# Linear-attention block with layer norms and a ternary-weight feed-forward network

A Trainium2 kernel in raw Bass, and a series of changes to it. Each change is traced through the code, then its result is given.

The attention phase walks over batches; while one batch is computed, the sync engine loads the next into the other half of the double buffers `xc` and `xt`, each half with its own load semaphore. The tensor engine forms the products in PSUM, the scalar engine takes exponentials and rounds operands to their high parts, the vector engine does reductions and low parts, and the GPSIMD engine does subtractions, normalisation and the `pow` of the variances. Every hand-over is a semaphore, and most awaited counts grow linearly with the batch index `b`, which is a Python integer in unrolled batches and a register inside `Fori`. The feed-forward phase then reads `x1_scratch` in blocks of four token tiles, with hidden chunks passing through `a_hi` and `a_lo`. Its results leave through the two halves of `z`, whose stores are counted by one `o_out` semaphore per half.

## The inputs

The reference program's inputs, by name, type and shape:

~~~text
L0_attn_x: float32 [8, 1024, 256]
L0_attn_Wq: float32 [256, 256]
L0_attn_bq: float32 [256]
L0_attn_Wk: float32 [256, 256]
L0_attn_bk: float32 [256]
L0_attn_Wv: float32 [256, 256]
L0_attn_bv: float32 [256]
L0_attn_Wo: float32 [256, 256]
L0_attn_bo: float32 [256]
L0_attn_ln_g: float32 [256]
L0_attn_ln_b: float32 [256]
L0_ffn_ln1_g: float32 [256]
L0_ffn_ln1_b: float32 [256]
L0_ffn_w1: float32 [1024, 256]
L0_ffn_b1: float32 [1024]
L0_ffn_ln2_g: float32 [1024]
L0_ffn_ln2_b: float32 [1024]
L0_ffn_w2: float32 [256, 1024]
L0_ffn_b2: float32 [256]
~~~

## The kernel

This version passes the check below. Parts that the changes do not touch are left out, as marked.

~~~python
from contextlib import ExitStack
import numpy as np
import concourse.bass as bass
from concourse import mybir
F32 = mybir.dt.float32
F32R = mybir.dt.float32r
ALU = mybir.AluOpType
ACT = mybir.ActivationFunctionType
AX_X = mybir.AxisListType.X
P = 128
EPS = 1e-5
VEC = {}
_at = 0
for _name, _n in (("bk", 2), ("ln_g", 2), ("ln_b", 2), ("ln1_g", 2), ("ln1_b", 2),
                  ("b1", 8), ("ln2_g", 8), ("ln2_b", 8)):
    VEC[_name] = (_at, _n)
    _at += _n
NVEC = _at
ROW = {"bq": 0, "bv": 1, "bo": 2, "b2": 3}
def wait_for(eng, semaphore, count):
    if not isinstance(count, int) or count > 0:
        eng.wait_ge(semaphore, count)
def attention_phase(nc, x_tok, x_chan, wq, wk, wv, wo, vecs_d, rows_d, ident_d, mask_d, x1_scratch):
    NB, _, T, C = x_tok.shape
    N = T * P
    CH = C // P
    D = 16
    HEADS = C // D
    PAIRS = T // 2
    GROUP = 4
    NG = T // GROUP
    RW = C + P
    assert NB % 2 == 0 and CH == 2 and T == 8
    with ExitStack() as ctx:
        def sb(name, shape, dt=F32):
            return ctx.enter_context(nc.sbuf_tensor(name, shape, dt))
        def sem(name):
            return ctx.enter_context(nc.semaphore(name))
        ring = ctx.enter_context(nc.psum_tensor("ring", [P, 4, 512], F32))
        qps = ctx.enter_context(nc.psum_tensor("qps", [P, 2, 512], F32))
        stA = ctx.enter_context(nc.psum_tensor("stA", [P, 512], F32))
        stB = ctx.enter_context(nc.psum_tensor("stB", [P, 512], F32))
# ... lines 43 to 87 left out
        nhalf = sb("nhalf", [P, T])
        fence = sb("fence", [P, 1])
        xt_in = [sem(f"xt_in{n}") for n in range(2)]
        xc_in = [sem(f"xc_in{n}") for n in range(2)]
        w_in = sem("w_in")
        v_in = sem("v_in")
        consts, half_ok = sem("consts"), sem("half_ok")
        w_scaled = sem("w_scaled")
        w_split_hi = sem("w_split_hi")
        w_split = sem("w_split")
        rows_mm = sem("rows_mm")
        rows_ok = sem("rows_ok")
        xc_hi_ok, xc_lo_ok = sem("xc_hi_ok"), sem("xc_lo_ok")
# ... lines 101 to 115 left out
        Z_CREDIT = T
        def vec(name, c):
            return vecs[:, VEC[name][0] + c:VEC[name][0] + c + 1]
        def s_cols(c):
            return (0, P) if c == 0 else (C, RW)
        def m_cols(c):
            return (P, RW) if c == 0 else (0, C)
        def split3(a_hi, a_lo, b_hi, b_lo):
            return ((a_hi, b_hi), (a_lo, b_hi), (a_hi, b_lo))
        def batches(eng, body):
            for par in range(2):
                body(par, 0, par, True)
            with eng.Fori(1, NB // 2 - 1) as i:
                for par in range(2):
                    body(2 * i + par, i, par, True)
            for par in range(2):
                body(NB - 2 + par, NB // 2 - 1, par, par == 0)
        def nxt(i, par):
            return (i, 1) if par == 0 else (i + 1, 0)
        block = ctx.enter_context(nc.Block())
        @block.sync
        def _(sp):
            sp.dma_start(w_raw[:, 0], wq).then_inc(w_in, 16)
            sp.dma_start(vecs[:], vecs_d).then_inc(v_in, 16)
            sp.dma_start(rows[:], rows_d).then_inc(v_in, 16)
            sp.dma_start(xc[:, 0], x_chan[0]).then_inc(xc_in[0], 16)
            for n, w in ((1, wk), (2, wv), (3, wo)):
                sp.dma_start(w_raw[:, n], w).then_inc(w_in, 16)
            sp.dma_start(ident[:], ident_d).then_inc(v_in, 16)
            sp.dma_start(mask[:], mask_d).then_inc(v_in, 16)
            sp.dma_start(xt[:, 0], x_tok[0]).then_inc(xt_in[0], 16)
            def step(b, i, par, has_next):
                if has_next:
                    ni, npar = nxt(i, par)
                    nb = b + 1 if isinstance(b, int) else sp.snap(b + 1)
                    wait_for(sp, xc_lo_ok, b)
                    sp.dma_start(xc[:, npar], x_chan[bass.ds(nb, 1)].rearrange("o p c n -> (o p) c n")
                                 ).then_inc(xc_in[npar], 16)
                    sp.wait_ge(z_ok, Z_CREDIT + T * b)
                    sp.dma_start(xt[:, npar], x_tok[bass.ds(nb, 1)].rearrange("o p t c -> (o p) t c")
                                 ).then_inc(xt_in[npar], 16)
                for g in range(NG):
                    sp.wait_ge(x1_ok, T * b + GROUP * (g + 1))
                    sp.dma_start(x1_scratch[bass.ds(b, 1), :, g * GROUP:(g + 1) * GROUP].rearrange(
                        "o p t c -> (o p) t c"), z[:, g * GROUP:(g + 1) * GROUP]).then_inc(x1_out, 16)
            batches(sp, step)
            sp.wait_ge(x1_out, 16 * NG * NB)
        @block.gpsimd
        def _(pool):
            nc.gpsimd.memset(nhalf[:], -0.5).then_inc(half_ok, 1)
            def chan_lo(b, par, n):
                pool.wait_ge(xc_in[par], 16 * n)
                pool.wait_ge(xc_hi_ok, b + 1)
                nc.gpsimd.tensor_tensor(xc_lo[:], xc[:, par], xc_hi[:].bitcast(F32), ALU.subtract
                                        ).then_inc(xc_lo_ok, 1)
            def tok_lo(b, par, n):
                pool.wait_ge(xt_in[par], 16 * n)
                pool.wait_ge(xt_hi_ok, b + 1)
                nc.gpsimd.tensor_tensor(xt_lo[:], xt[:, par], xt_hi[:].bitcast(F32), ALU.subtract
                                        ).then_inc(xt_lo_ok, 1)
            def tok_c(b, par):
                pool.wait_ge(xt_lo_ok, b + 1)
                if isinstance(b, int) and b == 0:
                    pool.wait_ge(rows_ok, 2)
                nc.gpsimd.tensor_tensor(xt[:, par], xt[:, par],
                                        c_row[:].rearrange("p (o c) -> p o c", o=1).to_broadcast([P, T, C]),
                                        ALU.add).then_inc(xt_c_ok, 1)
            def q_normalise(b, g):
                pool.wait_ge(q_inv, NG * b + g + 1)
                v = qw[:, g * GROUP:(g + 1) * GROUP].rearrange("p t (h d) -> p (t h) d", d=D)
                nc.gpsimd.tensor_tensor(
                    v, v, qinv[:, g].rearrange("p (h o) -> p h o", o=1).to_broadcast([P, GROUP * HEADS, D]),
                    ALU.mult).then_inc(q_norm, 1)
            def rstd(out, var, ready, n, done, g):
                pool.wait_ge(ready, n)
                gs = slice(g * GROUP, (g + 1) * GROUP)
                nc.gpsimd.tensor_tensor(out[:, gs], var[:, gs], nhalf[:, gs], ALU.pow).then_inc(done, 1)
            pool.wait_ge(half_ok, 1)
            chan_lo(0, 0, 1)
            tok_lo(0, 0, 1)
            tok_c(0, 0)
            for g in range(NG):
                q_normalise(0, g)
            def step(b, i, par, has_next):
                ni, npar = nxt(i, par)
                if has_next:
                    pool.wait_ge(k_mm, CH * (b + 1))
                    chan_lo(b + 1, npar, ni + 1)
                    pool.wait_ge(xe_mm, b + 1)
                    tok_lo(b + 1, npar, ni + 1)
                rstd(rsA, veA, a_eps, NG * b + 1, a_rstd, 0)
                if has_next:
                    q_normalise(b + 1, 0)
                rstd(rsZ, veZ, z_eps, NG * b + 1, z_rstd, 0)
                if has_next:
                    tok_c(b + 1, npar)
                rstd(rsA, veA, a_eps, NG * b + 2, a_rstd, 1)
                rstd(rsZ, veZ, z_eps, NG * b + 2, z_rstd, 1)
                if has_next:
                    q_normalise(b + 1, 1)
            batches(pool, step)
        @block.scalar
        def _(act):
            def chan_hi(b, par, n):
                act.wait_ge(xc_in[par], 16 * n)
                nc.scalar.copy(xc_hi[:], xc[:, par]).then_inc(xc_hi_ok, 1)
            def tok_hi(b, par, n):
                act.wait_ge(xt_in[par], 16 * n)
                nc.scalar.copy(xt_hi[:], xt[:, par]).then_inc(xt_hi_ok, 1)
            def q_exponent(b, g):
                act.wait_ge(q_sub, PAIRS * b + 2 * (g + 1))
                v = qw[:, g * GROUP:(g + 1) * GROUP]
                nc.scalar.activation(v, v, ACT.Exp).then_inc(q_exp, 1)
            chan_hi(0, 0, 1)
            tok_hi(0, 0, 1)
            for g in range(NG):
                q_exponent(0, g)
            def step(b, i, par, has_next):
                ni, npar = nxt(i, par)
                for c in range(CH):
                    act.wait_ge(k_bias, CH * b + c + 1)
                    wait_for(act, et_tr, PAIRS * b)
                    wait_for(act, e_inv, CH * b)
                    nc.scalar.activation(ek[:, c], ring[:, 2 * c:2 * c + 2].rearrange("p a n -> p (a n)"),
                                         ACT.Exp, bias=kbias[:, c:c + 1], accum_out=esum[:, c:c + 1]
                                         ).then_inc(k_exp, 1)
                if has_next:
                    chan_hi(b + 1, npar, ni + 1)
                wait_for(act, ap_mm, T * b)
                for n in range(PAIRS):
                    act.wait_ge(pt_tr, PAIRS * b + n + 1)
                    c, g = n // NG, n % NG
                    nc.scalar.copy(pt_hi[:, c, g * 512:(g + 1) * 512], ring[:, n]).then_inc(pt_hi_ok, 1)
                wait_for(act, xe_mm, b)
                for n in range(PAIRS):
                    act.wait_ge(et_tr, PAIRS * b + n + 1)
                    nc.scalar.copy(et_hi[:, 2 * n:2 * n + 2].rearrange("p t c -> p (t c)"), ring[:, n]
                                   ).then_inc(et_hi_ok, 1)
                act.wait_ge(xe_mm, b + 1)
                wait_for(act, s_mm, b)
                nc.scalar.copy(xe_hi[:].rearrange("p a c -> p (a c)"), stA[:]).then_inc(xe_hi_ok, 1)
                act.wait_ge(st_tr, b + 1)
                wait_for(act, m_mm, b)
                nc.scalar.copy(st_hi[:].rearrange("p a c -> p (a c)"), stA[:, 0:C]).then_inc(st_hi_ok, 1)
                act.wait_ge(m_cent, CH * (b + 1))
                nc.scalar.copy(r_hi[:], r_f[:]).then_inc(r_hi_ok, 1)
                if has_next:
                    tok_hi(b + 1, npar, ni + 1)
                    q_exponent(b + 1, 0)
                for g in range(NG):
                    act.wait_ge(z_nmr, NG * b + g + 1)
                    act.wait_ge(z_rstd, NG * b + g + 1)
                    for t in range(g * GROUP, (g + 1) * GROUP):
                        nc.scalar.activation(z[:, t], z[:, t], ACT.Identity, bias=nmr[:, t:t + 1],
                                             scale=rsZ[:, t:t + 1]).then_inc(x1_ok, 1)
                    if g == 0 and has_next:
                        q_exponent(b + 1, 1)
            batches(act, step)
        @block.vector
        def _(dve):
            nc.vector.memset(ones[:], 1.0).then_inc(consts, 1)
            nc.vector.memset(part[:].bitcast(F32), 1.0 / P).then_inc(consts, 1)
            nc.vector.memset(veZ[:], 1.0).then_inc(z_ok, Z_CREDIT)
            def split_lo(out, full, hi):
                return nc.vector.tensor_tensor(out, full, hi.bitcast(F32), ALU.subtract)
# ... lines 281 to 300 left out
            def q_centre(b, v):
                dve.wait_ge(q_mm, PAIRS * b + v + 1)
                src = qps[:, v % 2].rearrange("p (h d) -> p h d", d=D)
                nc.vector.tensor_reduce(qmx[:, v % 2], src, AX_X, ALU.max).then_inc(q_max, 1)
                dve.wait_ge(q_max, PAIRS * b + v + 1)
                nc.vector.tensor_tensor(
                    qw[:, 2 * v:2 * v + 2].rearrange("p t (h d) -> p (t h) d", d=D), src,
                    qmx[:, v % 2].rearrange("p (h o) -> p h o", o=1).to_broadcast([P, 2 * HEADS, D]),
                    ALU.subtract).then_inc(q_sub, 1)
            def q_denominator(b, g):
                dve.wait_ge(q_exp, NG * b + g + 1)
                nc.vector.tensor_reduce(qsum[:, g], qw[:, g * GROUP:(g + 1) * GROUP].rearrange(
                    "p t (h d) -> p (t h) d", d=D), AX_X, ALU.add).then_inc(q_sum, 1)
                dve.wait_ge(q_sum, NG * b + g + 1)
                nc.vector.reciprocal(qinv[:, g], qsum[:, g]).then_inc(q_inv, 1)
            for v in range(PAIRS):
                q_centre(0, v)
            for g in range(NG):
                q_denominator(0, g)
            def step(b, i, par, has_next):
                for c in range(CH):
                    dve.wait_ge(k_mm, CH * b + c + 1)
                    wait_for(dve, k_exp, CH * b)
                    nc.vector.tensor_reduce(kmx[:, c:c + 1], ring[:, 2 * c:2 * c + 2].rearrange(
                        "p a n -> p (a n)"), AX_X, ALU.max).then_inc(k_max, 1)
                    dve.wait_ge(k_max, CH * b + c + 1)
                    nc.vector.tensor_tensor(kbm[:, c:c + 1], kmx[:, c:c + 1], vec("bk", c), ALU.add
                                            ).then_inc(k_maxb, 1)
                    dve.wait_ge(k_maxb, CH * b + c + 1)
                    nc.vector.tensor_tensor(kbias[:, c:c + 1], vec("bk", c), kbm[:, c:c + 1], ALU.subtract
                                            ).then_inc(k_bias, 1)
                for n in range(PAIRS):
                    dve.wait_ge(pt_hi_ok, PAIRS * b + n + 1)
                    c, g = n // NG, n % NG
                    seg = slice(g * 512, (g + 1) * 512)
                    split_lo(pt_lo[:, c, seg], ring[:, n], pt_hi[:, c, seg]).then_inc(pt_lo_ok, 1)
                for c in range(CH):
                    dve.wait_ge(k_exp, CH * b + c + 1)
                    nc.vector.reciprocal(einv[:, c:c + 1], esum[:, c:c + 1]).then_inc(e_inv, 1)
                for n in range(PAIRS):
                    dve.wait_ge(et_hi_ok, PAIRS * b + n + 1)
                    split_lo(et_lo[:, 2 * n:2 * n + 2].rearrange("p t c -> p (t c)"), ring[:, n],
                             et_hi[:, 2 * n:2 * n + 2].rearrange("p t c -> p (t c)")).then_inc(et_lo_ok, 1)
# ... lines 344 to 346 left out
                if has_next:
                    q_centre(b + 1, 0)
                dve.wait_ge(s_mm, b + 1)
                dve.wait_ge(e_inv, CH * (b + 1))
                for c in range(CH):
                    nc.vector.scalar_tensor_tensor(
                        out=s_f[:, c], in0=stB[:, c * C + c * P:c * C + (c + 1) * P], scalar=einv[:, c:c + 1],
                        in1=rows[:, ROW["bv"], c * P:(c + 1) * P], op0=ALU.mult, op1=ALU.add).then_inc(s_norm, 1)
                dve.wait_ge(s_norm, CH * (b + 1))
                wait_for(dve, r_lo_ok, b)
                for c in range(CH):
                    s0, s1 = s_cols(c)
                    nc.vector.tensor_tensor(r_f[:, c, s0:s1], s_f[:, c], mask[:], ALU.mult).then_inc(s_mask, 1)
                dve.wait_ge(s_mask, CH * (b + 1))
                for c in range(CH):
                    s0, s1 = s_cols(c)
                    nc.vector.tensor_reduce(srow[:, c:c + 1], r_f[:, c, s0:s1], AX_X, ALU.add).then_inc(s_sum, 1)
                dve.wait_ge(s_sum, CH * (b + 1))
                nc.vector.tensor_scalar(nmean[:], srow[:], -1.0 / C, None, ALU.mult).then_inc(s_mean, 1)
                if has_next:
                    q_centre(b + 1, 1)
                dve.wait_ge(st_hi_ok, b + 1)
                split_lo(st_lo[:].rearrange("p a c -> p (a c)"), stA[:, 0:C],
                         st_hi[:].rearrange("p a c -> p (a c)")).then_inc(st_lo_ok, 1)
                dve.wait_ge(m_mm, b + 1)
                dve.wait_ge(s_mean, b + 1)
                for c in range(CH):
                    m0, m1 = m_cols(c)
                    nc.vector.scalar_tensor_tensor(
                        out=r_f[:, c, m0:m1], in0=u_row[:], scalar=nmean[:, c:c + 1],
                        in1=stB[:, c * C:(c + 1) * C], op0=ALU.mult, op1=ALU.add).then_inc(m_cent, 1)
                dve.wait_ge(r_hi_ok, b + 1)
                split_lo(r_lo[:], r_f[:], r_hi[:]).then_inc(r_lo_ok, 1)
# ... lines 380 to 382 left out
                for g in range(NG):
                    ts = range(g * GROUP, (g + 1) * GROUP)
                    gs = slice(g * GROUP, (g + 1) * GROUP)
                    for t in ts:
                        dve.wait_ge(ap_mm, T * b + t + 1)
                        nc.vector.bn_stats(bnA[:, t], ring[:, t % 4].rearrange("p (a c) -> p a c", c=P)[:, 0:4:3]
                                           ).then_inc(a_stat, 1)
# ... lines 390 to 393 left out
                    dve.wait_ge(a_var, T * b + GROUP * (g + 1))
                    nc.vector.tensor_scalar(veA[:, gs], mvA[:, gs, 1], EPS, None, ALU.add).then_inc(a_eps, 1)
                    if g == 0 and has_next:
                        q_centre(b + 1, 3)
                    dve.wait_ge(a_rstd, NG * b + g + 1)
                    dve.wait_ge(xt_c_ok, b + 1)
                    wait_for(dve, x1_out, 16 * NG * b)
                    for t in ts:
                        nc.vector.scalar_tensor_tensor(
                            out=z[:, t], in0=ring[:, t % 4, P:P + C], scalar=rsA[:, t:t + 1],
                            in1=xt[:, par, t], op0=ALU.mult, op1=ALU.add).then_inc(z_ok, 1)
                    for t in ts:
                        dve.wait_ge(z_ok, Z_CREDIT + T * b + t + 1)
# ... lines 407 to 411 left out
                    dve.wait_ge(z_var, T * b + GROUP * (g + 1))
                    nc.vector.tensor_scalar(veZ[:, gs], mvZ[:, gs, 1], EPS, None, ALU.add).then_inc(z_eps, 1)
                    dve.wait_ge(z_rstd, NG * b + g + 1)
                    nc.vector.scalar_tensor_tensor(
                        out=nmr[:, gs], in0=mvZ[:, gs, 0], scalar=-1.0, in1=rsZ[:, gs],
                        op0=ALU.mult, op1=ALU.mult).then_inc(z_nmr, 1)
                if has_next:
                    q_denominator(b + 1, 1)
            batches(dve, step)
        @block.tensor
        def _(pe):
            pe.wait_ge(consts, 2)
            pe.wait_ge(w_scaled, 2 * CH)
            pe.wait_ge(v_in, 64)
            for dst, src in ((stA, w_raw[:, 3]), (stB, lnb_wo[:])):
                for c in range(CH):
                    last = nc.tensor.matmul(dst[:, 0:C], ones[:], src[:, c], start=(c == 0), stop=(c == CH - 1))
            last.then_inc(rows_mm, 1)
            pe.wait_ge(w_split, 2)
            def q_product(b, v):
                pe.wait_ge(xc_hi_ok, b + 1)
                pe.wait_ge(xc_lo_ok, b + 1)
                if True:
                    wait_for(pe, q_sub, PAIRS * b + v - 1)
                for h in range(2):
                    t = 2 * v + h
                    out = qps[:, v % 2, h * C:(h + 1) * C]
                    nc.tensor.matmul(out, part[:], bq_hi[:], start=(h == 0), stop=False, skip_group_check=True)
                    nc.tensor.matmul(out, part[:], bq_lo[:], start=False, stop=False, skip_group_check=True)
                    for c in range(CH):
                        ts = slice(t * P, (t + 1) * P)
                        for k, (a, w) in enumerate(split3(xc_hi[:, c, ts], xc_lo[:, c, ts],
                                                          w_hi[:, 0, c], w_lo[:, 0, c])):
                            last = nc.tensor.matmul(out, a, w, start=False, stop=(c == CH - 1 and k == 2),
                                                    skip_group_check=True)
                last.then_inc(q_mm, 1)
            for v in range(PAIRS):
                q_product(0, v)
            def step(b, i, par, has_next):
# ... lines 451 to 469 left out
                def state_product(n):
                    pe.wait_ge(et_lo_ok, PAIRS * b + n + 1)
                    for t in (2 * n, 2 * n + 1):
                        for a in range(CH):
                            as_ = slice(a * P, (a + 1) * P)
                            for k, (x, e) in enumerate(split3(xt_hi[:, t, as_], xt_lo[:, t, as_],
                                                              et_hi[:, t], et_lo[:, t])):
                                last = nc.tensor.matmul(
                                    stA[:, a * C:(a + 1) * C], x, e, start=(t == 0 and a == 0 and k == 0),
                                    stop=(t == T - 1 and k == 2), skip_group_check=True)
                    return last
                for n in range(PAIRS):
                    pe.wait_ge(pt_lo_ok, PAIRS * b + n + 1)
                    for h in range(2):
                        for c in range(CH):
                            t = 2 * n + h
                            last = nc.tensor.transpose(ring[:, n, h * C + c * P:h * C + (c + 1) * P],
                                                       ek[:, c, t * P:(t + 1) * P], ident[:])
                    last.then_inc(et_tr, 1)
                    if n == 0:
                        pe.wait_ge(xt_lo_ok, b + 1)
                        wait_for(pe, st_lo_ok, b)
                    if n >= 1:
                        state_product(n - 1)
                state_product(PAIRS - 1).then_inc(xe_mm, 1)
                if has_next:
                    q_product(b + 1, 0)
                pe.wait_ge(xe_lo_ok, b + 1)
                wait_for(pe, m_cent, CH * b)
                for d in range(CH):
                    for a in range(CH):
                        ds = slice(d * P, (d + 1) * P)
                        for k, (l, r) in enumerate(split3(xe_hi[:, a, ds], xe_lo[:, a, ds],
                                                          w_hi[:, 2, a], w_lo[:, 2, a])):
                            last = nc.tensor.matmul(stB[:, d * C:(d + 1) * C], l, r,
                                                    start=(d == 0 and a == 0 and k == 0),
                                                    stop=(a == CH - 1 and k == 2), skip_group_check=True)
                last.then_inc(s_mm, 1)
                if has_next:
                    q_product(b + 1, 1)
# ... lines 510 to 513 left out
                last.then_inc(st_tr, 1)
                pe.wait_ge(st_lo_ok, b + 1)
                for c in range(CH):
                    for k, (l, r) in enumerate(split3(st_hi[:, c], st_lo[:, c], w_hi[:, 3, c], w_lo[:, 3, c])):
# ... lines 518 to 538 left out
def feed_forward_phase(nc, x1_scratch, w1, w2, vecs_d, rows_d, ident_d, out):
    NB, _, T, C = x1_scratch.shape
    CH = C // P
    F = w1.shape[2]
    FC = F // P
    TB = 4
    TOK = TB * P
    NK = NB * T // TB
    DEPTH = 4
    LAG = 3
    POOL_SQ = 3
    assert NK % 2 == 0 and T == 2 * TB
    with ExitStack() as ctx:
        def sb(name, shape, dt=F32):
            return ctx.enter_context(nc.sbuf_tensor("ff_" + name, shape, dt))
        def sem(name):
            return ctx.enter_context(nc.semaphore("ff_" + name))
        hps = ctx.enter_context(nc.psum_tensor("hps", [P, 2, TOK], F32))
        tps = ctx.enter_context(nc.psum_tensor("tps", [P, 2, TOK], F32))
        yps = ctx.enter_context(nc.psum_tensor("yps", [P, 2, TB, C], F32))
# ... lines 559 to 591 left out
        rsH = sb("rsH", [P, TB])
        gain = sb("gain", [P, TB])
        yc = sb("yc", [P, TB, C])
        nhalf = sb("nhalf", [P, TB])
        fence = sb("fence", [P, 1])
        x1_in = [sem(f"x1_in{n}") for n in range(2)]
        w_in, v_in, consts, half_ok = sem("w_in"), sem("v_in"), sem("consts"), sem("half_ok")
        w_abs, w_sum, w_mean, w_scale, w_step = (sem(s) for s in ("w_abs", "w_sum", "w_mean", "w_scale", "w_step"))
        w_neg, w_pos, w_tern, w_sc2 = (sem(s) for s in ("w_neg", "w_pos", "w_tern", "w_sc2"))
        fold_mm, fold_t, fold_ok = sem("fold_mm"), sem("fold_t"), sem("fold_ok")
        n_stat, n_var, n_eps, n_rstd, n_ok = (sem(s) for s in ("n_stat", "n_var", "n_eps", "n_rstd", "n_ok"))
        x1c_ok = sem("x1c_ok")
        ht_tr, ht_hi_ok, ht_lo_ok = (sem(s) for s in ("ht_tr", "ht_hi_ok", "ht_lo_ok"))
        h_mm, gelu_ok, hi_ok, lo_ok, sq_ok = (sem(s) for s in ("h_mm", "gelu_ok", "hi_ok", "lo_ok", "sq_ok"))
        y_mm = sem("y_mm")
        sum_g, sum_p, sum_q = sem("sum_g"), sem("sum_p"), sem("sum_q")
        r_tr, r_sum, r_mean, r_sq, r_var, r_eps, r_rstd, r_gain = (
            sem(s) for s in ("r_tr", "r_sum", "r_mean", "r_sq", "r_var", "r_eps", "r_rstd", "r_gain"))
        yc_ok, z_ok, z_stat, z_var, z_eps, z_rstd, z_nmr, o_ok = (
            sem(s) for s in ("yc_ok", "z_ok", "z_stat", "z_var", "z_eps", "z_rstd", "z_nmr", "o_ok"))
        o_out = [sem(f"o_out{n}") for n in range(2)]
        Q_ADDS = FC - POOL_SQ
        P_ADDS = POOL_SQ - 1
        def vec(name, c):
            return vecs[:, VEC[name][0] + c:VEC[name][0] + c + 1]
        def blocks(eng, body):
            for par in range(2):
                body(par, 0, par, par == 0, False)
            with eng.Fori(1, NK // 2 - 1) as i:
                for par in range(2):
                    body(2 * i + par, i, par, False, False)
            for par in range(2):
                body(NK - 2 + par, NK // 2 - 1, par, False, par == 1)
        block = ctx.enter_context(nc.Block())
        @block.sync
        def _(sp):
            sp.dma_start(w1f[:], w1).then_inc(w_in, 16)
            sp.dma_start(w2f[:], w2).then_inc(w_in, 16)
            sp.dma_start(x1[:, 0], x1_scratch[0, :, 0:TB]).then_inc(x1_in[0], 16)
            sp.dma_start(vecs[:], vecs_d).then_inc(v_in, 16)
            sp.dma_start(rows[:], rows_d).then_inc(v_in, 16)
            sp.dma_start(ident[:], ident_d).then_inc(v_in, 16)
            def step(k, i, par, first, last):
                if not last:
                    if not first:
                        sp.wait_ge(n_ok, TB * k)
                        sp.wait_ge(x1c_ok, k)
                    src = x1_scratch[bass.ds(i, 1), :, TB:T] if par == 0 else x1_scratch[bass.ds(i + 1, 1), :, 0:TB]
                    sp.dma_start(x1[:, 1 - par], src.rearrange("o p t c -> (o p) t c")).then_inc(x1_in[1 - par], 16)
                if not first:
                    store(sp, k - 1, i if par == 1 else i - 1, 1 - par)
            def store(sp, k, i, par):
                dst = out.rearrange("b p t c -> (b p) t c")[bass.ds(i * P, P), par * TB:(par + 1) * TB]
                sp.wait_ge(o_ok, TB * (k + 1))
                sp.dma_start(dst, z[:, par]).then_inc(o_out[par], 16)
            blocks(sp, step)
            store(sp, NK - 1, NK // 2 - 1, 1)
            for par in range(2):
                sp.wait_ge(o_out[par], 8 * NK)
        @block.gpsimd
        def _(pool):
            nc.gpsimd.memset(nhalf[:], -0.5).then_inc(half_ok, 1)
            pool.wait_ge(half_ok, 1)
            def pow_half(o, v, ready, n, done):
                pool.wait_ge(ready, n)
                nc.gpsimd.tensor_tensor(o[:], v[:], nhalf[:], ALU.pow).then_inc(done, 1)
            def keep_residual(k, par, n):
                pool.wait_ge(x1_in[par], 16 * n)
                if isinstance(k, int) and k == 0:
                    pool.wait_ge(fold_ok, 3)
                if not (isinstance(k, int) and k < 2):
                    pool.wait_ge(z_ok, TB * (k - 1))
                nc.gpsimd.tensor_tensor(x1c[:, par], x1[:, par],
                                        c_row[:].rearrange("p (o c) -> p o c", o=1).to_broadcast([P, TB, C]),
                                        ALU.add).then_inc(x1c_ok, 1)
            pow_half(rs1, ve1, n_eps, 1, n_rstd)
            def step(k, i, par, first, last):
                keep_residual(k, par, i + 1)
                if not first:
                    tail_rstd(k - 1, 0)
                for m in range(1, FC):
                    pool.wait_ge(gelu_ok, FC * k + m + 1)
                    if m > 1:
                        pool.wait_ge(sum_g, (FC - 1) * k + m - 1)
                    elif not (isinstance(k, int) and k < 2):
                        pool.wait_ge(r_tr, k - 1)
                    a = gel[:, 0] if m == 1 else acc[:, par, 0]
                    nc.gpsimd.tensor_tensor(acc[:, par, 0], a, gel[:, m], ALU.add).then_inc(sum_g, 1)
                    if 1 <= m < POOL_SQ:
                        pool.wait_ge(sq_ok, FC * k + m + 1)
                        if m > 1:
                            pool.wait_ge(sum_p, P_ADDS * k + m - 1)
                        elif not first:
                            pool.wait_ge(sum_q, Q_ADDS * k)
                        a = sq[:, 0] if m == 1 else accp[:]
                        nc.gpsimd.tensor_tensor(accp[:], a, sq[:, m], ALU.add).then_inc(sum_p, 1)
                    if m == 3 and not first:
                        tail_rstd(k - 1, 1)
                    if m == 5 and not last:
                        pow_half(rs1, ve1, n_eps, k + 2, n_rstd)
            def tail_rstd(k, part):
                if part == 0:
                    return
                pow_half(rsH, var, r_eps, k + 1, r_rstd)
                pow_half(rsZ, veZ, z_eps, k + 1, z_rstd)
            blocks(pool, step)
            tail_rstd(NK - 1, 1)
        @block.scalar
        def _(act):
            def ht_high(k, par):
                for c in range(CH):
                    act.wait_ge(ht_tr, CH * k + c + 1)
                    nc.scalar.activation(ht_hi[:, par, c], tps[:, c], ACT.Copy, scale=vec("ln1_g", c)
                                         ).then_inc(ht_hi_ok, 1)
            def normalise_out(k, par):
                act.wait_ge(z_nmr, k + 1)
                for t in range(TB):
                    nc.scalar.activation(z[:, par, t], z[:, par, t], ACT.Identity, bias=nmr[:, t:t + 1],
                                         scale=rsZ[:, t:t + 1]).then_inc(o_ok, 1)
            act.wait_ge(v_in, 48)
            ht_high(0, 0)
            act.wait_ge(w_step, 1)
            act.wait_ge(fold_ok, 1)
            def step(k, i, par, first, last):
                for m in range(FC):
                    act.wait_ge(h_mm, FC * k + m + 1)
                    if not first:
                        act.wait_ge(lo_ok, FC * (k - 1) + m + 1)
                        if m < FC and m >= 1:
                            act.wait_ge(sum_g, (FC - 1) * (k - 1) + m)
                        else:
                            act.wait_ge(sum_g, (FC - 1) * (k - 1) + 1)
                    nc.scalar.activation(gel[:, m], hps[:, m % 2], ACT.Gelu, bias=bias1[:, m:m + 1],
                                         scale=wstep[:, 0:1]).then_inc(gelu_ok, 1)
                    act.wait_ge(gelu_ok, FC * k + m + 1)
                    n = m - DEPTH
                    if n >= 0 or not first:
                        act.wait_ge(y_mm, FC * k + n + 1)
                    nc.scalar.activation(a_hi[:, m % DEPTH], gel[:, m], ACT.Copy, scale=vec("ln2_g", m)
                                         ).then_inc(hi_ok, 1)
                    if not first:
                        act.wait_ge(sum_q, Q_ADDS * k)
                        act.wait_ge(sum_p, P_ADDS * k)
                    nc.scalar.activation(sq[:, m], gel[:, m], ACT.Square).then_inc(sq_ok, 1)
                    if m == 6 and not last:
                        ht_high(k + 1, 1 - par)
                    if m == 5 and not first:
                        normalise_out(k - 1, 1 - par)
            blocks(act, step)
            normalise_out(NK - 1, 1)
        @block.vector
        def _(dve):
# ... lines 744 to 782 left out
            def norm_stats(k, par, n):
                dve.wait_ge(x1_in[par], 16 * n)
                for t in range(TB):
                    nc.vector.bn_stats(bn1[:, t], x1[:, par, t]).then_inc(n_stat, 1)
                dve.wait_ge(n_stat, TB * (k + 1))
                nc.vector.memset(fence[:], 0.0)
                for t in range(TB):
                    nc.vector.bn_aggr(mv1[:, t], bn1[:, t]).then_inc(n_var, 1)
                dve.wait_ge(n_var, TB * (k + 1))
                nc.vector.tensor_scalar(ve1[:], mv1[:, :, 1], EPS, None, ALU.add).then_inc(n_eps, 1)
            def norm_apply(k, par):
                dve.wait_ge(n_rstd, k + 1)
                if not (isinstance(k, int) and k == 0):
                    dve.wait_ge(ht_tr, CH * k)
                for t in range(TB):
                    nc.vector.tensor_scalar(xn[:, t], x1[:, par, t], mv1[:, t, 0:1], rs1[:, t:t + 1],
                                            ALU.subtract, ALU.mult).then_inc(n_ok, 1)
# ... lines 800 to 805 left out
            def hidden_stats(k):
                dve.wait_ge(r_tr, k + 1)
                nc.vector.tensor_reduce(sums[:], tps[:].rearrange("p a (t n) -> p (a t) n", n=P), AX_X, ALU.add
                                        ).then_inc(r_sum, 1)
                dve.wait_ge(r_sum, k + 1)
                nc.vector.tensor_scalar(nmu[:], sums[:, 0:TB], -1.0 / F, None, ALU.mult).then_inc(r_mean, 1)
                dve.wait_ge(r_mean, k + 1)
                nc.vector.tensor_tensor(msq[:], nmu[:], nmu[:], ALU.mult).then_inc(r_sq, 1)
                dve.wait_ge(r_sq, k + 1)
                nc.vector.scalar_tensor_tensor(out=var[:], in0=sums[:, TB:2 * TB], scalar=1.0 / F, in1=msq[:],
                                               op0=ALU.mult, op1=ALU.subtract).then_inc(r_var, 1)
                dve.wait_ge(r_var, k + 1)
                nc.vector.tensor_scalar(var[:], var[:], 0.0, EPS, ALU.max, ALU.add).then_inc(r_eps, 1)
            def centre_y(k, par):
                dve.wait_ge(y_mm, FC * (k + 1))
                for t in range(TB):
                    nc.vector.scalar_tensor_tensor(
                        out=yc[:, t], in0=u_row[:], scalar=nmu[:, t:t + 1], in1=yps[:, par, t],
                        op0=ALU.mult, op1=ALU.add).then_inc(yc_ok, 1)
            def residual(k, par, uses):
                dve.wait_ge(r_rstd, k + 1)
                nc.vector.tensor_scalar(gain[:], rsH[:], wstep[:, 1:2], None, ALU.mult).then_inc(r_gain, 1)
                dve.wait_ge(r_gain, k + 1)
                dve.wait_ge(yc_ok, TB * (k + 1))
                dve.wait_ge(x1c_ok, k + 1)
                if not (isinstance(uses, int) and uses == 0):
                    dve.wait_ge(o_out[par], 16 * uses)
                for t in range(TB):
                    nc.vector.scalar_tensor_tensor(
                        out=z[:, par, t], in0=yc[:, t], scalar=gain[:, t:t + 1], in1=x1c[:, par, t],
                        op0=ALU.mult, op1=ALU.add).then_inc(z_ok, 1)
                for t in range(TB):
                    dve.wait_ge(z_ok, TB * k + t + 1)
                    nc.vector.bn_stats(bnZ[:, t], z[:, par, t]).then_inc(z_stat, 1)
                dve.wait_ge(z_stat, TB * (k + 1))
                nc.vector.memset(fence[:], 0.0)
                for t in range(TB):
                    nc.vector.bn_aggr(mvZ[:, t], bnZ[:, t]).then_inc(z_var, 1)
                dve.wait_ge(z_var, TB * (k + 1))
                nc.vector.tensor_scalar(veZ[:], mvZ[:, :, 1], EPS, None, ALU.add).then_inc(z_eps, 1)
            def out_bias(k):
                dve.wait_ge(z_rstd, k + 1)
                if not (isinstance(k, int) and k == 0):
                    dve.wait_ge(o_ok, TB * k)
                nc.vector.scalar_tensor_tensor(out=nmr[:], in0=mvZ[:, :, 0], scalar=-1.0, in1=rsZ[:],
                                               op0=ALU.mult, op1=ALU.mult).then_inc(z_nmr, 1)
# ... lines 852 to 854 left out
            def step(k, i, par, first, last):
                ni = i if par == 0 else i + 1
                for m in range(FC):
                    dve.wait_ge(hi_ok, FC * k + m + 1)
                    nc.vector.scalar_tensor_tensor(
                        out=a_lo[:, m % DEPTH], in0=gel[:, m], scalar=vec("ln2_g", m),
                        in1=a_hi[:, m % DEPTH].bitcast(F32), op0=ALU.mult, op1=ALU.subtract).then_inc(lo_ok, 1)
                    if m > POOL_SQ:
                        j = m - POOL_SQ
                        dve.wait_ge(sq_ok, FC * k + m + 1)
                        if j > 1:
                            dve.wait_ge(sum_q, Q_ADDS * k + j - 1)
                        a = sq[:, POOL_SQ] if j == 1 else acc[:, par, 1]
                        nc.vector.tensor_tensor(acc[:, par, 1], a, sq[:, m], ALU.add).then_inc(sum_q, 1)
                    if m == 0 and not last:
                        norm_stats(k + 1, 1 - par, ni + 1)
                    if m == 3 and not first:
                        hidden_stats(k - 1)
                        centre_y(k - 1, 1 - par)
                        residual(k - 1, 1 - par, i if par == 1 else i - 1)
                        out_bias(k - 1)
                    if m == 5 and not last:
                        norm_apply(k + 1, 1 - par)
                    if m == 6 and not last:
                        ht_low(k + 1, 1 - par)
                dve.wait_ge(sum_q, Q_ADDS * (k + 1) - 1)
                dve.wait_ge(sum_p, P_ADDS * (k + 1))
                nc.vector.tensor_tensor(acc[:, par, 1], acc[:, par, 1], accp[:], ALU.add).then_inc(sum_q, 1)
            blocks(dve, step)
            hidden_stats(NK - 1)
            centre_y(NK - 1, 1)
            residual(NK - 1, 1, NK // 2 - 1)
            out_bias(NK - 1)
        @block.tensor
        def _(pe):
            pe.wait_ge(consts, 1)
            pe.wait_ge(w_abs, 2)
            nc.tensor.matmul(hps[:, 0, 0:2], ones[:], wabs[:], start=True, stop=True).then_inc(w_sum, 1)
            pe.wait_ge(w_tern, 2)
            pe.wait_ge(v_in, 48)
            for m in range(FC):
                for c in range(CH):
# ... lines 897 to 957 left out
_INS = ["x_tok", "x_chan", "wq", "wk", "wv", "wo", "w1", "w2", "vecs", "rows", "ident", "mask"]
def program(nc, a, out):
    NB, _, T, C = a["x_tok"].shape
    x1 = nc.dram_tensor("x1_scratch", (NB, P, T, C), F32, kind="Internal").ap()
# ... lines 962 to 964 left out
def kernel(**inputs):
# ... lines 966 to 969 left out
    B, N, C = x.shape
    T = N // P
    x_tok = x.reshape(B, P, T, C)
    def kxn(w):
        wt = w.T
        return np.ascontiguousarray(wt.reshape(wt.shape[0] // P, P, wt.shape[1]).transpose(1, 0, 2))
    def col(v):
        return v.reshape(-1, P).T
# ... lines 978 to 993 left out
    a = {n: nc.dram_tensor(f"in_{n}_dram", arrays[f"in_{n}_dram"].shape, F32, kind="ExternalInput").ap()
         for n in _INS}
    out = nc.dram_tensor("out_0_dram", (B, P, T, C), F32, kind="ExternalOutput").ap()
# ... lines 997 to 1000 left out
~~~

## The check

Each version is built for the chip and then run in the instruction-level simulator with its race detector on. The run must end, and the outputs must be finite and agree with the reference within bounds. A version can fail by a data race (a PSUM bank conflict among them), a semaphore race, a deadlock, NaN or inf, wrong values, a read of memory that it has not written, or a refusal by the build. The simulator fills memory that was never written with NaN and refuses most reads of bytes that still belong to an earlier tile.

## Change 1, to the kernel above

~~~diff
--- before.py
+++ after.py
@@ -17,9 +17,6 @@
     _at += _n
 NVEC = _at
 ROW = {"bq": 0, "bv": 1, "bo": 2, "b2": 3}
-def wait_for(eng, semaphore, count):
-    if not isinstance(count, int) or count > 0:
-        eng.wait_ge(semaphore, count)
 def attention_phase(nc, x_tok, x_chan, wq, wk, wv, wo, vecs_d, rows_d, ident_d, mask_d, x1_scratch):
     NB, _, T, C = x_tok.shape
     N = T * P
@@ -148,7 +145,7 @@
                 if has_next:
                     ni, npar = nxt(i, par)
                     nb = b + 1 if isinstance(b, int) else sp.snap(b + 1)
-                    wait_for(sp, xc_lo_ok, b)
+                    sp.wait_ge(xc_lo_ok, b)
                     sp.dma_start(xc[:, npar], x_chan[bass.ds(nb, 1)].rearrange("o p c n -> (o p) c n")
                                  ).then_inc(xc_in[npar], 16)
                     sp.wait_ge(z_ok, Z_CREDIT + T * b)
@@ -234,28 +231,28 @@
                 ni, npar = nxt(i, par)
                 for c in range(CH):
                     act.wait_ge(k_bias, CH * b + c + 1)
-                    wait_for(act, et_tr, PAIRS * b)
-                    wait_for(act, e_inv, CH * b)
+                    act.wait_ge(et_tr, PAIRS * b)
+                    act.wait_ge(e_inv, CH * b)
                     nc.scalar.activation(ek[:, c], ring[:, 2 * c:2 * c + 2].rearrange("p a n -> p (a n)"),
                                          ACT.Exp, bias=kbias[:, c:c + 1], accum_out=esum[:, c:c + 1]
                                          ).then_inc(k_exp, 1)
                 if has_next:
                     chan_hi(b + 1, npar, ni + 1)
-                wait_for(act, ap_mm, T * b)
+                act.wait_ge(ap_mm, T * b)
                 for n in range(PAIRS):
                     act.wait_ge(pt_tr, PAIRS * b + n + 1)
                     c, g = n // NG, n % NG
                     nc.scalar.copy(pt_hi[:, c, g * 512:(g + 1) * 512], ring[:, n]).then_inc(pt_hi_ok, 1)
-                wait_for(act, xe_mm, b)
+                act.wait_ge(xe_mm, b)
                 for n in range(PAIRS):
                     act.wait_ge(et_tr, PAIRS * b + n + 1)
                     nc.scalar.copy(et_hi[:, 2 * n:2 * n + 2].rearrange("p t c -> p (t c)"), ring[:, n]
                                    ).then_inc(et_hi_ok, 1)
                 act.wait_ge(xe_mm, b + 1)
-                wait_for(act, s_mm, b)
+                act.wait_ge(s_mm, b)
                 nc.scalar.copy(xe_hi[:].rearrange("p a c -> p (a c)"), stA[:]).then_inc(xe_hi_ok, 1)
                 act.wait_ge(st_tr, b + 1)
-                wait_for(act, m_mm, b)
+                act.wait_ge(m_mm, b)
                 nc.scalar.copy(st_hi[:].rearrange("p a c -> p (a c)"), stA[:, 0:C]).then_inc(st_hi_ok, 1)
                 act.wait_ge(m_cent, CH * (b + 1))
                 nc.scalar.copy(r_hi[:], r_f[:]).then_inc(r_hi_ok, 1)
@@ -320,7 +317,7 @@
             def step(b, i, par, has_next):
                 for c in range(CH):
                     dve.wait_ge(k_mm, CH * b + c + 1)
-                    wait_for(dve, k_exp, CH * b)
+                    dve.wait_ge(k_exp, CH * b)
                     nc.vector.tensor_reduce(kmx[:, c:c + 1], ring[:, 2 * c:2 * c + 2].rearrange(
                         "p a n -> p (a n)"), AX_X, ALU.max).then_inc(k_max, 1)
                     dve.wait_ge(k_max, CH * b + c + 1)
@@ -353,7 +350,7 @@
                         out=s_f[:, c], in0=stB[:, c * C + c * P:c * C + (c + 1) * P], scalar=einv[:, c:c + 1],
                         in1=rows[:, ROW["bv"], c * P:(c + 1) * P], op0=ALU.mult, op1=ALU.add).then_inc(s_norm, 1)
                 dve.wait_ge(s_norm, CH * (b + 1))
-                wait_for(dve, r_lo_ok, b)
+                dve.wait_ge(r_lo_ok, b)
                 for c in range(CH):
                     s0, s1 = s_cols(c)
                     nc.vector.tensor_tensor(r_f[:, c, s0:s1], s_f[:, c], mask[:], ALU.mult).then_inc(s_mask, 1)
@@ -397,7 +394,7 @@
                         q_centre(b + 1, 3)
                     dve.wait_ge(a_rstd, NG * b + g + 1)
                     dve.wait_ge(xt_c_ok, b + 1)
-                    wait_for(dve, x1_out, 16 * NG * b)
+                    dve.wait_ge(x1_out, 16 * NG * b)
                     for t in ts:
                         nc.vector.scalar_tensor_tensor(
                             out=z[:, t], in0=ring[:, t % 4, P:P + C], scalar=rsA[:, t:t + 1],
@@ -431,8 +428,8 @@
             def q_product(b, v):
                 pe.wait_ge(xc_hi_ok, b + 1)
                 pe.wait_ge(xc_lo_ok, b + 1)
-                if True:
-                    wait_for(pe, q_sub, PAIRS * b + v - 1)
+                if not (isinstance(b, int) and PAIRS * b + v - 1 <= 0):
+                    pe.wait_ge(q_sub, PAIRS * b + v - 1)
                 for h in range(2):
                     t = 2 * v + h
                     out = qps[:, v % 2, h * C:(h + 1) * C]
@@ -488,14 +485,14 @@
                     last.then_inc(et_tr, 1)
                     if n == 0:
                         pe.wait_ge(xt_lo_ok, b + 1)
-                        wait_for(pe, st_lo_ok, b)
+                        pe.wait_ge(st_lo_ok, b)
                     if n >= 1:
                         state_product(n - 1)
                 state_product(PAIRS - 1).then_inc(xe_mm, 1)
                 if has_next:
                     q_product(b + 1, 0)
                 pe.wait_ge(xe_lo_ok, b + 1)
-                wait_for(pe, m_cent, CH * b)
+                pe.wait_ge(m_cent, CH * b)
                 for d in range(CH):
                     for a in range(CH):
                         ds = slice(d * P, (d + 1) * P)
~~~

The change deletes `wait_for`, turns its calls into plain `wait_ge` calls that are also emitted with a count of 0 in the first batch, and gives `q_product` its own guard. Two things are to be checked: whether a `wait_ge` with count 0 builds and passes at once in batch 0, and whether the guard on `q_sub` in `q_product` keeps every non-positive count from being emitted.

In the first unrolled pass `b` is the integer 0, so `act.wait_ge(et_tr, PAIRS * b)`, `act.wait_ge(e_inv, CH * b)`, `dve.wait_ge(r_lo_ok, b)` and `pe.wait_ge(m_cent, CH * b)` all ask for 0. A semaphore counts up from 0, so a comparison with 0 holds on the untouched counter and no engine stops. The feed-forward phase already contains a wait whose count, held in a register, is 0 at run time: `dve.wait_ge(o_out[par], 16 * uses)` has `uses` equal to `i - 1`, which is 0 on its loop's first trip. Batch 0 has no predecessor to protect. From `b` = 1 on, the helper emitted these very waits.

In `q_product`, `PAIRS` is 4. The calls `q_product(0, v)` give counts -1, 0, 1 and 2; the guard drops the first two and keeps 1 and 2, exactly where `qps[:, v % 2]` is reused. Inside `step` the argument is `b + 1`: integer 1 gives at least 4 + 0 - 1 = 3, and registers, starting at `b` = 2, give at least 11. No count of 0 or less is emitted there.

Verdict: it passes the check.

Result: the version passed the check.

## Change 2, to the kernel above

~~~diff
--- before.py
+++ after.py
@@ -123,9 +123,7 @@
         def split3(a_hi, a_lo, b_hi, b_lo):
             return ((a_hi, b_hi), (a_lo, b_hi), (a_hi, b_lo))
         def batches(eng, body):
-            for par in range(2):
-                body(par, 0, par, True)
-            with eng.Fori(1, NB // 2 - 1) as i:
+            with eng.Fori(0, NB // 2 - 1) as i:
                 for par in range(2):
                     body(2 * i + par, i, par, True)
             for par in range(2):
@@ -148,7 +146,7 @@
                 if has_next:
                     ni, npar = nxt(i, par)
                     nb = b + 1 if isinstance(b, int) else sp.snap(b + 1)
-                    wait_for(sp, xc_lo_ok, b)
+                    sp.wait_ge(xc_lo_ok, b)
                     sp.dma_start(xc[:, npar], x_chan[bass.ds(nb, 1)].rearrange("o p c n -> (o p) c n")
                                  ).then_inc(xc_in[npar], 16)
                     sp.wait_ge(z_ok, Z_CREDIT + T * b)
@@ -234,14 +232,14 @@
                 ni, npar = nxt(i, par)
                 for c in range(CH):
                     act.wait_ge(k_bias, CH * b + c + 1)
-                    wait_for(act, et_tr, PAIRS * b)
-                    wait_for(act, e_inv, CH * b)
+                    act.wait_ge(et_tr, PAIRS * b)
+                    act.wait_ge(e_inv, CH * b)
                     nc.scalar.activation(ek[:, c], ring[:, 2 * c:2 * c + 2].rearrange("p a n -> p (a n)"),
                                          ACT.Exp, bias=kbias[:, c:c + 1], accum_out=esum[:, c:c + 1]
                                          ).then_inc(k_exp, 1)
                 if has_next:
                     chan_hi(b + 1, npar, ni + 1)
-                wait_for(act, ap_mm, T * b)
+                act.wait_ge(ap_mm, T * b)
                 for n in range(PAIRS):
                     act.wait_ge(pt_tr, PAIRS * b + n + 1)
                     c, g = n // NG, n % NG
@@ -488,14 +486,14 @@
                     last.then_inc(et_tr, 1)
                     if n == 0:
                         pe.wait_ge(xt_lo_ok, b + 1)
-                        wait_for(pe, st_lo_ok, b)
+                        pe.wait_ge(st_lo_ok, b)
                     if n >= 1:
                         state_product(n - 1)
                 state_product(PAIRS - 1).then_inc(xe_mm, 1)
                 if has_next:
                     q_product(b + 1, 0)
                 pe.wait_ge(xe_lo_ok, b + 1)
-                wait_for(pe, m_cent, CH * b)
+                pe.wait_ge(m_cent, CH * b)
                 for d in range(CH):
                     for a in range(CH):
                         ds = slice(d * P, (d + 1) * P)
~~~

The change drops the unrolled first pair from `batches`, starts its `Fori` at 0, and turns several `wait_for` calls into plain `wait_ge`. Two things are to be checked: whether every wait whose register count is 0 in the first pass is met without a prior increment, and whether all work that depends on `b` being the integer 0, such as the `rows_ok` wait in `tok_c`, is still emitted.

On the loop's first trip `i` is 0, and `b = 2 * i + par` is a register worth 0 for `par` 0. The plain waits `sp.wait_ge(xc_lo_ok, b)` and `act.wait_ge(et_tr, PAIRS * b)` then compare with 0. The remaining `wait_for` calls see a non-integer count, so they emit waits as well, such as the one on `xe_mm` with `b`. Semaphores start at 0, so each is met with no increment. `sp.wait_ge(z_ok, Z_CREDIT + T * b)` asks for 8, which the `veZ` memset supplies in one increment of `Z_CREDIT`. `q_product(b + 1, v)` waits for at least 4 - 1 = 3, never a negative value.

The test `isinstance(b, int) and b == 0` in `tok_c` is reached by `tok_c(0, 0)`, which stands before `batches(pool, step)`; its `rows_ok` wait is still emitted, ahead of all later Pool work. Calls in `step` pass `b + 1`, which is never 0. `chan_hi(0, 0, 1)`, `q_centre(0, v)` and `q_product(0, v)` stand outside the loop too. For a register, `nb` comes from `sp.snap(b + 1)`.

Verdict: it passes the check.

Result: the version passed the check.

## Change 3, on top of change 1

~~~diff
--- before.py
+++ after.py
@@ -17,6 +17,9 @@
     _at += _n
 NVEC = _at
 ROW = {"bq": 0, "bv": 1, "bo": 2, "b2": 3}
+def wait_for(eng, semaphore, count):
+    if not isinstance(count, int) or count > 0:
+        eng.wait_ge(semaphore, count)
 def attention_phase(nc, x_tok, x_chan, wq, wk, wv, wo, vecs_d, rows_d, ident_d, mask_d, x1_scratch):
     NB, _, T, C = x_tok.shape
     N = T * P
@@ -120,9 +123,7 @@
         def split3(a_hi, a_lo, b_hi, b_lo):
             return ((a_hi, b_hi), (a_lo, b_hi), (a_hi, b_lo))
         def batches(eng, body):
-            for par in range(2):
-                body(par, 0, par, True)
-            with eng.Fori(1, NB // 2 - 1) as i:
+            with eng.Fori(0, NB // 2 - 1) as i:
                 for par in range(2):
                     body(2 * i + par, i, par, True)
             for par in range(2):
~~~

The change starts the `Fori` in `batches` at 0 in place of the unrolled first pair, and adds back a `wait_for` helper that no printed line calls. Two things are to be checked: whether the loop and the tail together run each batch exactly once with right buffers and counts, and whether the zero-count waits in `step` hold back nothing when `b` is a register.

`eng.Fori(0, NB // 2 - 1)` gives `i` from 0 to `NB // 2 - 2`, since the tail takes `i` = `NB // 2 - 1` itself. With `par` 0 and 1 the loop covers batches 0 to `NB - 3`, and the tail covers `NB - 2` and `NB - 1`: each once. `nxt(0, 0)` is (0, 1), so batch 1 uses buffer 1 and waits for 16 on `xc_in[1]`. `nxt(0, 1)` is (1, 0), so batch 2 uses buffer 0 and waits for 32, the first 16 having come from the load of batch 0 before the loop. Buffers and counts agree.

On the first trip, with `par` 0, `b` is a register worth 0, so `act.wait_ge(xe_mm, b)`, `dve.wait_ge(k_exp, CH * b)` and `dve.wait_ge(x1_out, 16 * NG * b)` compare with 0, which a counter starting at 0 meets. `sp.wait_ge(z_ok, Z_CREDIT + T * b)` asks for 8, given by the `veZ` memset. `q_product(b + 1, v)` asks for at least 3. The negative count belongs to `q_product(0, 0)`, where an integer triggers the guard. The helper is only a Python definition and emits nothing.

Verdict: it passes the check.

Result: the version passed the check.

## Change 4, on top of change 3

~~~diff
--- before.py
+++ after.py
@@ -17,9 +17,6 @@
     _at += _n
 NVEC = _at
 ROW = {"bq": 0, "bv": 1, "bo": 2, "b2": 3}
-def wait_for(eng, semaphore, count):
-    if not isinstance(count, int) or count > 0:
-        eng.wait_ge(semaphore, count)
 def attention_phase(nc, x_tok, x_chan, wq, wk, wv, wo, vecs_d, rows_d, ident_d, mask_d, x1_scratch):
     NB, _, T, C = x_tok.shape
     N = T * P
@@ -607,7 +604,7 @@
             sem(s) for s in ("r_tr", "r_sum", "r_mean", "r_sq", "r_var", "r_eps", "r_rstd", "r_gain"))
         yc_ok, z_ok, z_stat, z_var, z_eps, z_rstd, z_nmr, o_ok = (
             sem(s) for s in ("yc_ok", "z_ok", "z_stat", "z_var", "z_eps", "z_rstd", "z_nmr", "o_ok"))
-        o_out = [sem(f"o_out{n}") for n in range(2)]
+        o_out = sem("o_out")
         Q_ADDS = FC - POOL_SQ
         P_ADDS = POOL_SQ - 1
         def vec(name, c):
@@ -641,11 +638,10 @@
             def store(sp, k, i, par):
                 dst = out.rearrange("b p t c -> (b p) t c")[bass.ds(i * P, P), par * TB:(par + 1) * TB]
                 sp.wait_ge(o_ok, TB * (k + 1))
-                sp.dma_start(dst, z[:, par]).then_inc(o_out[par], 16)
+                sp.dma_start(dst, z[:, par]).then_inc(o_out, 16)
             blocks(sp, step)
             store(sp, NK - 1, NK // 2 - 1, 1)
-            for par in range(2):
-                sp.wait_ge(o_out[par], 8 * NK)
+            sp.wait_ge(o_out, 16 * NK)
         @block.gpsimd
         def _(pool):
             nc.gpsimd.memset(nhalf[:], -0.5).then_inc(half_ok, 1)
@@ -820,14 +816,14 @@
                     nc.vector.scalar_tensor_tensor(
                         out=yc[:, t], in0=u_row[:], scalar=nmu[:, t:t + 1], in1=yps[:, par, t],
                         op0=ALU.mult, op1=ALU.add).then_inc(yc_ok, 1)
-            def residual(k, par, uses):
+            def residual(k, par):
                 dve.wait_ge(r_rstd, k + 1)
                 nc.vector.tensor_scalar(gain[:], rsH[:], wstep[:, 1:2], None, ALU.mult).then_inc(r_gain, 1)
                 dve.wait_ge(r_gain, k + 1)
                 dve.wait_ge(yc_ok, TB * (k + 1))
                 dve.wait_ge(x1c_ok, k + 1)
-                if not (isinstance(uses, int) and uses == 0):
-                    dve.wait_ge(o_out[par], 16 * uses)
+                if not (isinstance(k, int) and k < 2):
+                    dve.wait_ge(o_out, 16 * (k - 1))
                 for t in range(TB):
                     nc.vector.scalar_tensor_tensor(
                         out=z[:, par, t], in0=yc[:, t], scalar=gain[:, t:t + 1], in1=x1c[:, par, t],
@@ -869,7 +865,7 @@
                     if m == 3 and not first:
                         hidden_stats(k - 1)
                         centre_y(k - 1, 1 - par)
-                        residual(k - 1, 1 - par, i if par == 1 else i - 1)
+                        residual(k - 1, 1 - par)
                         out_bias(k - 1)
                     if m == 5 and not last:
                         norm_apply(k + 1, 1 - par)
@@ -881,7 +877,7 @@
             blocks(dve, step)
             hidden_stats(NK - 1)
             centre_y(NK - 1, 1)
-            residual(NK - 1, 1, NK // 2 - 1)
+            residual(NK - 1, 1)
             out_bias(NK - 1)
         @block.tensor
         def _(pe):
~~~

The change replaces the per-buffer `o_out` semaphores of the feed-forward phase by a single one and derives the wait in `residual` from `k`. Two things are to be checked: whether `o_out` at `16 * (k - 1)` proves that block `k - 2`'s store has finished reading `z[:, par]`, and whether the `k < 2` guard and that count are right for both integer and register `k`.

Every store adds 16 to the one `o_out`; store `k - 2`, from `z[:, par]`, is meant to bring it to `16 * (k - 1)`. Store `k - 1`, from the other half, is issued once `sp.wait_ge(o_ok, TB * (k + 1))` is met for its block, that is after `normalise_out(k - 1, ...)`. The sync engine does not wait there for store `k - 2`, nor for `residual(k, par)`. At `residual(NK - 1, 1)` stores `NK - 3` and `NK - 2` can both be in flight. The Trainium skill's "DMA: Bandwidth & Descriptors" says that a 128-partition transfer runs on 16 engines, each posting its own +1. Fifteen from store `k - 2` and one from store `k - 1` make up the awaited 16. The wait passes, and `scalar_tensor_tensor` overwrites `z[:, par]` while one engine may still have to read it.

The guard is sound as arithmetic: `residual(0, 0)` gets an integer and skips, and the first register call has `k` = 1 and count 0, with no earlier store from `z[:, 1]`. The total is right, but it does not name the store, so the wait is a semaphore race with real harm.

Verdict: it fails with a semaphore race.

Result: the version failed with a semaphore race.

~~~text
SemaphoreRace: DVE (I-4333) waits for semaphore $217 ff_o_out >= 224, which can be met by SP (I-2652) (incremented it to 224) and also by SP (I-2654) (incremented it to 240): on hardware the wait may pass after either.
~~~
